# A change to a kernel

A Trainium2 kernel in raw Bass. Each change is traced through the code before it is run; then its result is given, and at the end why.

## The inputs

The reference program's inputs, by name, type and shape:

~~~text
L0_attn_x: float32 [1, 1024, 256]
L0_attn_wq: float32 [2048, 256]
L0_attn_wk: float32 [512, 256]
L0_attn_wv: float32 [512, 256]
L0_attn_wo: float32 [256, 2048]
L0_attn_q_gamma: float32 [128]
L0_attn_k_gamma: float32 [128]
L0_ffn_sw1: float32 [2, 256, 176]
L0_ffn_sb1: float32 [2, 176]
L0_ffn_sw2: float32 [2, 176, 256]
L0_ffn_sb2: float32 [2, 256]
L0_ffn_rw1: float32 [32, 256, 176]
L0_ffn_rb1: float32 [32, 176]
L0_ffn_rw2: float32 [32, 176, 256]
L0_ffn_rb2: float32 [32, 256]
L0_ffn_router_w: float32 [256, 32]
L0_ffn_router_b: float32 [32]
~~~

## The kernel

This version passes the check below. Parts that the changes do not touch are left out, as marked.

~~~python
from contextlib import ExitStack
import concourse.bass as bass
from concourse import mybir
F32 = mybir.dt.float32
F32R = mybir.dt.float32r
U32 = mybir.dt.uint32
ALU = mybir.AluOpType
ACT = mybir.ActivationFunctionType
AX = mybir.AxisListType
P = 128
T, D = 1024, 256
H, KVH, HD = 16, 4, 128
G = H // KVH
NT = T // P
DC = D // P
QB = 512
NB = T // QB
CAP, RMS_EPS, LN_EPS = 50.0, 1e-6, 1e-5
SCALE = HD ** -0.5
NE, NS, HID, TOPK = 32, 2, 176, 6
EROWS = P // NE
NROUTED = HID // EROWS
NSHARED = -(-NS * HID // P)
HEAD_STEPS = (
# ... lines 25 to 30 left out
STEP_WIDTH = (1024, 1024, 512, 1024, 1024)
STEP_MASKS = (((0, 1, 128), (512, 2, 128)), (), ((0, 2, 256),), (), ((0, 1, 128), (512, 2, 128)))
STEP_ADDS = (
# ... lines 34 to 39 left out
NSTEP = len(HEAD_STEPS)
STEPS = G * NSTEP
PAIRS = NB * G
HI_ON_ACT = (1, 3)
HALF = NT // NB
LOOP_START = 10
def last_step(p):
    return NSTEP * (p // NB) + (2, 4)[p % NB]
def pairs(n, lag, end):
    return [p for p in range(NB * end // NSTEP) if last_step(p) + lag == n]
def q_heads(n, lead, end):
    return [j for j in range(2, end // NSTEP) if NSTEP * j - lead == n]
def q_halves(n, leads, end):
    return [(j, b) for b in range(NB) for j in q_heads(n, leads[b], end)]
OUT_UNITS = [(b, d) for b in range(NB) for d in range(DC)]
OUT_STEP = 25
LOOP, LAST = 2 * STEPS, STEPS
def slots(uses):
    return {u: (i % 2, uses[i - 2] if i >= 2 else None) for i, u in enumerate(uses)}
def step_uses(n, end):
    uses = []
    if OUT_STEP <= n < OUT_STEP + len(OUT_UNITS):
        uses.append(("out", n - OUT_STEP))
    if n + 2 < end:
        uses.append(("scores", n + 2))
    uses += [("q", j) for j in q_heads(n, 10, end)]
    return uses
FIRST_USES = [u for k in range(KVH) for u in (("q", k - KVH), ("v", k))] + [("q", 0), ("q", 1), ("scores", 0), ("scores", 1)]
PLAN_FIRST = slots(FIRST_USES + [u for n in range(LOOP_START) for u in step_uses(n, LOOP)])
CARRIED = [("scores", LOOP_START), ("scores", LOOP_START + 1)]
PLAN_LOOP = slots(CARRIED + [u for n in range(LOOP_START, LOOP_START + STEPS) for u in step_uses(n, LOOP)])
PLAN_LAST = slots(CARRIED + [u for n in range(LOOP_START, LOOP_START + STEPS) for u in step_uses(n, LAST)])
# ... lines 72 to 74 left out
    def __init__(self, sem, per_round=1, credit=0, unit=1):
        self.sem, self.per_round, self.credit, self.unit = sem, per_round, credit, unit
    def value(self, g, n):
        return g * (self.per_round * self.unit) + (n + 1 + self.credit) * self.unit
def f32(ap):
    return ap.bitcast(F32)
def split3(stat_hi, stat_lo, move_hi, move_lo):
    return ((stat_hi, move_hi), (stat_lo, move_hi), (stat_hi, move_lo))
ADDS = [(h, i, a) for h in range(LOOP // NSTEP) for i in range(NSTEP) for a in STEP_ADDS[i]]
def last_add(n):
    return max(k for k, (h, i, _) in enumerate(ADDS) if NSTEP * h + i == n)
def attention(nc, kept, dram):
    resT, ident, minus_half = kept["resT"], kept["ident"], kept["minus_half"]
    with ExitStack() as ctx:
        def sb(name, shape, dt=F32):
            return ctx.enter_context(nc.sbuf_tensor(name, shape, dt))
        def signal(name, per_round=1, credit=0, unit=1):
            return Signal(ctx.enter_context(nc.semaphore(name)), per_round, credit, unit)
# ... lines 93 to 103 left out
        q_rinv = sb("q_rinv", [P, NB, HALF])
        q_norm = sb("q_norm", [P, NB, QB])
        qT_hi, qT_lo = sb("qT_hi", [P, 2, T], F32R), sb("qT_lo", [P, 2, T], F32R)
        k_norm = sb("k_norm", [P, KVH, T])
        v_all = sb("v_all", [P, KVH, NT, HD])
# ... lines 109 to 112 left out
        prob_hi, prob_lo = sb("prob_hi", [P, 2, 1024], F32R), sb("prob_lo", [P, 2, 1024], F32R)
        prob_sum = sb("prob_sum", [P, 2, NB, QB])
        inv_sum = sb("inv_sum", [P, NB, HALF])
        o_raw = sb("o_raw", [P, NB, QB])
        o_norm = sb("o_norm", [P, NB, QB])
        oT_hi, oT_lo = sb("oT_hi", [P, G, T], F32R), sb("oT_lo", [P, G, T], F32R)
        wkv_raw = [capped[:, n, :].rearrange("p (c k) -> p c k", c=DC) for n in range(2)]
        wkv_hi = [oT_hi[:, n, :].rearrange("p (c k) -> p c k", c=DC) for n in range(2)]
        wkv_lo = [oT_lo[:, n, :].rearrange("p (c k) -> p c k", c=DC) for n in range(2)]
        psum = ctx.enter_context(nc.psum_tensor("psum_attn", [P, 8, 512], F32))
        slot = [psum[:, 2 * s:2 * s + 2, :].rearrange("p b c -> p (b c)") for s in range(2)]
        o_ps = [psum[:, 4 + b, :] for b in range(NB)]
        x_ps = [psum[:, 6 + b, :] for b in range(NB)]
        def norm_ps(j, b):
            return (o_ps if j in (1, -1, -3) else x_ps)[b]
        def square_of(j):
            return prob[:, 0, :] if j in (1, -1, -3) else q_square[:]
        def raw_of(j):
            return prob[:, 1, :] if j in (1, -1, -3) else q_raw[:]
# ... lines 132 to 150 left out
        q_normed = signal("q_normed", NB * G, credit=NB * KVH)
        q_hi_done = signal("q_hi_done", NB * G)
        q_split = signal("q_split", NB * G)
        k_hi_done, k_split = signal("k_hi_done", NB), signal("k_split", NB)
        v_hi_done, v_split = signal("v_hi_done", NB), signal("v_split", NB)
# ... lines 156 to 158 left out
        masked = signal("masked", 3 * G)
        hi_act = signal("hi_act", len(HI_ON_ACT) * G)
        hi_dve = signal("hi_dve", (NSTEP - len(HI_ON_ACT)) * G)
        prob_split = signal("prob_split", STEPS)
        added = signal("added", len(ADDS) // 2)
        weighted = signal("weighted", STEPS)
        sums_done = signal("sums_done", PAIRS)
# ... lines 166 to 168 left out
        o_normed = signal("o_normed", PAIRS)
        o_hi_done = signal("o_hi_done", PAIRS)
        o_split = signal("o_split", PAIRS)
        out_projected = signal("out_projected", len(OUT_UNITS))
        res_added = signal("res_added", len(OUT_UNITS))
        def hi_event(n):
            h, i = divmod(n, NSTEP)
            if i in HI_ON_ACT:
                return hi_act, h * len(HI_ON_ACT) + HI_ON_ACT.index(i)
            rest = [j for j in range(NSTEP) if j not in HI_ON_ACT]
            return hi_dve, h * len(rest) + rest.index(i)
        def mask_event(n):
            return 3 * (n // NSTEP) + (n % NSTEP) // 2
        def q_dst(j, b):
            return k_norm[:, j + KVH, b * QB:(b + 1) * QB] if j < 0 else q_norm[:, b, :]
        block = ctx.enter_context(nc.Block())
        @block.sync
        def _(sp):
            sp.dma_start(resT[:], dram["xT"]).then_inc(x_in.sem, 16)
            for n in range(2):
                sp.dma_start(wkv_raw[n], dram["wkv"][n]).then_inc(wkv_in[n].sem, 16)
            sp.dma_start(gammas[:], dram["gammas"]).then_inc(gammas_in.sem, 16)
            sp.dma_start(wq_raw[:], dram["wq"][0]).then_inc(wq_in.sem, 16)
            with sp.Fori(0, KVH - 1) as g:
                sp.wait_ge(wo_split.sem, wo_split.value(g, -1))
                sp.dma_start(wo_raw[:], dram["wo"][g]).then_inc(wo_in.sem, 16)
                sp.wait_ge(wq_split.sem, wq_split.value(g, 0))
                sp.dma_start(wq_raw[:], dram["wq"][g + 1]).then_inc(wq_in.sem, 16)
            sp.wait_ge(wo_split.sem, wo_split.value(KVH - 1, -1))
            sp.dma_start(wo_raw[:], dram["wo"][KVH - 1]).then_inc(wo_in.sem, 16)
        @block.gpsimd
        def _(pool):
            nc.gpsimd.memset(ones[:], 1.0).then_inc(consts.sem, 1)
            nc.gpsimd.memset(minus_half[:], -0.5).then_inc(consts.sem, 1)
            nc.gpsimd.memset(ident[:], 0.0).then_inc(consts.sem, 1)
            nc.gpsimd.memset(causal[:], 1.0).then_inc(consts.sem, 1)
            pool.wait_ge(consts.sem, consts.value(0, 3))
            nc.gpsimd.affine_select(out=ident[:], in_=ident[:], compare_op=ALU.not_equal, fill=1.0, base=0,
                                    pattern=[[-1, P]], channel_multiplier=1).then_inc(consts.sem, 1)
            nc.gpsimd.affine_select(out=causal[:], in_=causal[:], compare_op=ALU.is_ge, fill=0.0, base=0,
                                    pattern=[[0, 2], [1, P]], channel_multiplier=-1).then_inc(consts.sem, 1)
            pool.wait_ge(consts.sem, consts.value(0, 5))
            def inverse_rms(g, j, b):
                pool.wait_ge(q_var_done.sem, q_var_done.value(g, NB * j + b))
                nc.gpsimd.tensor_tensor(q_rinv[:, b, :], q_var[:, b, :], minus_half[:, 0:HALF],
                                        ALU.pow).then_inc(q_rinv_done.sem, 1)
            def step(g, n, end):
                if n < end and STEP_MASKS[n % NSTEP]:
                    pool.wait_ge(exp_done.sem, exp_done.value(g, n))
                    for first, blocks, stride in STEP_MASKS[n % NSTEP]:
                        part = prob[:, n % 2, first:first + blocks * stride].rearrange(
                            "p (b c) -> p b c", b=blocks)[:, :, 0:P]
                        last = nc.gpsimd.tensor_tensor(part, part, causal[:, 0:blocks, :], ALU.mult)
                    last.then_inc(masked.sem, 1)
                for j, b in q_halves(n, (7, 5), end):
                    inverse_rms(g, j, b)
            for j in range(-KVH, 2):
                for b in range(NB):
                    inverse_rms(0, j, b)
            for n in range(LOOP_START):
                step(0, n, LOOP)
            with pool.Fori(0, KVH - 1) as g:
                for n in range(LOOP_START, LOOP_START + STEPS):
                    step(g, n, LOOP)
            for n in range(LOOP_START, LOOP_START + STEPS):
                step(KVH - 1, n, LAST)
        @block.scalar
        def _(act):
            act.wait_ge(x_in.sem, x_in.value(0, 0))
            nc.scalar.activation(xT_hi[:], resT[:], ACT.Copy).then_inc(x_hi_done.sem, 1)
            act.wait_ge(wkv_in[1].sem, wkv_in[1].value(0, 0))
            nc.scalar.activation(wkv_hi[1], wkv_raw[1], ACT.Copy).then_inc(wkv_hi_done[1].sem, 1)
            act.wait_ge(gammas_in.sem, gammas_in.value(0, 0))
            def wq_hi_half(g, r):
                act.wait_ge(wq_in.sem, wq_in.value(g, r))
                if r > 0:
                    act.wait_ge(q_projected.sem, q_projected.value(g, G * r - 1))
                nc.scalar.activation(wq_hi[:], wq_raw[:], ACT.Copy).then_inc(wq_hi_done.sem, 1)
            def k_hi(g, r, b):
                cols = slice(b * QB, (b + 1) * QB)
                src = k_norm[:, r, cols] if isinstance(g, int) and g == 0 and r == 0 else k_norm[:, bass.ds(g + r, 1), cols]
                nc.scalar.activation(kT_hi[:, cols], src, ACT.Copy).then_inc(k_hi_done.sem, 1)
            def v_hi_half(g, r, b):
                tiles = slice(b * HALF, (b + 1) * HALF)
                src = v_all[:, r, tiles, :] if isinstance(g, int) and g == 0 and r == 0 else v_all[:, bass.ds(g + r, 1), tiles, :]
                nc.scalar.activation(v_hi[:, tiles, :], src, ACT.Copy).then_inc(v_hi_done.sem, 1)
            def leave_slot(g, j, plan):
                s, _ = plan["q", j]
                act.wait_ge(q_projected.sem, q_projected.value(g, j))
                before = j - 2 if j < 2 else j - 1
                if before >= -KVH:
                    act.wait_ge(q_summed.sem, q_summed.value(g, NB * before + NB - 1))
                nc.scalar.activation(square_of(j), slot[s], ACT.Square).then_inc(q_squared.sem, 1)
                if before >= -KVH:
                    act.wait_ge(q_normed.sem, q_normed.value(g, NB * before + NB - 1))
                gamma = gammas[:, 1:2] if j < 0 else gammas[:, 0:1]
                nc.scalar.activation(raw_of(j), slot[s], ACT.Copy, scale=gamma).then_inc(q_copied.sem, 1)
            def q_hi(g, j, b):
                act.wait_ge(q_normed.sem, q_normed.value(g, NB * j + b))
                nc.scalar.activation(qT_hi[:, j % 2, b * QB:(b + 1) * QB], q_norm[:, b, :],
                                     ACT.Copy).then_inc(q_hi_done.sem, 1)
            def step(g, n, end, plan):
                if n == LOOP_START and end == LOOP:
                    wq_hi_half(g, 1)
                for j in q_heads(n, 7, end):
                    leave_slot(g, j, plan)
                if n < end:
                    s, w = n % 2, STEP_WIDTH[n % NSTEP]
                    act.wait_ge(scored.sem, scored.value(g, n))
                    nc.scalar.activation(capped[:, s, 0:w], slot[plan["scores", n][0]][:, 0:w], ACT.Tanh,
                                         scale=SCALE / CAP).then_inc(tanh_done.sem, 1)
                    act.wait_ge(tanh_done.sem, tanh_done.value(g, n))
                    if n >= 2:
                        act.wait_ge(added.sem, added.value(g, last_add(n - 2)))
                    nc.scalar.activation(prob[:, s, 0:w], capped[:, s, 0:w], ACT.Exp,
                                         scale=CAP).then_inc(exp_done.sem, 1)
                    if n % NSTEP in HI_ON_ACT:
                        act.wait_ge(exp_done.sem, exp_done.value(g, n))
                        if n >= 2:
                            act.wait_ge(weighted.sem, weighted.value(g, n - 2))
                        nc.scalar.activation(prob_hi[:, s, 0:w], prob[:, s, 0:w], ACT.Copy).then_inc(hi_act.sem, 1)
                if n in (STEPS - 2, STEPS - 1) and end == LOOP:
                    k_hi(g, 1, n - (STEPS - 2))
                if n in (STEPS, STEPS + 1) and end == LOOP:
                    act.wait_ge(weighted.sem, weighted.value(g, n - 2))
                    v_hi_half(g, 1, n - STEPS)
                for p in pairs(n, 2, end):
                    act.wait_ge(weighted.sem, weighted.value(g, last_step(p)))
                    if p >= NB:
                        act.wait_ge(o_normed.sem, o_normed.value(g, p - NB))
                    nc.scalar.activation(o_raw[:, p % NB, :], o_ps[p % NB], ACT.Copy).then_inc(o_copied.sem, 1)
                for j, b in q_halves(n, (4, 2), end):
                    q_hi(g, j, b)
                for p in pairs(n, 6, end):
                    h, b = divmod(p, NB)
                    act.wait_ge(o_normed.sem, o_normed.value(g, p))
                    if p >= PAIRS:
                        act.wait_ge(out_projected.sem, out_projected.value(g, DC * b + DC - 1))
                    nc.scalar.activation(oT_hi[:, h % G, b * QB:(b + 1) * QB], o_norm[:, b, :],
                                         ACT.Copy).then_inc(o_hi_done.sem, 1)
                if n == LOOP_START + 2:
                    act.wait_ge(wo_in.sem, wo_in.value(g, 0))
                    nc.scalar.activation(wo_hi[:], wo_raw[:], ACT.Copy).then_inc(wo_hi_done.sem, 1)
            for j in range(-KVH, 2):
                leave_slot(0, j, PLAN_FIRST)
                if j < 0:
                    i = j + KVH
                    act.wait_ge(v_projected.sem, v_projected.value(0, i))
                    nc.scalar.activation(
                        v_all[:, :, 2 * i:2 * i + 2, :].rearrange("p g t c -> p t g c"),
                        slot[PLAN_FIRST["v", i][0]].rearrange("p (t g c) -> p t g c", t=2, g=KVH),
                        ACT.Copy).then_inc(v_copied.sem, 1)
                if j == -KVH:
# ... lines 322 to 331 left out
            for n in range(LOOP_START):
                step(0, n, LOOP, PLAN_FIRST)
            with act.Fori(0, KVH - 1) as g:
                for n in range(LOOP_START, LOOP_START + STEPS):
                    step(g, n, LOOP, PLAN_LOOP)
            for n in range(LOOP_START, LOOP_START + STEPS):
                step(KVH - 1, n, LAST, PLAN_LAST)
        @block.vector
        def _(dve):
            dve.sem_inc(wo_split.sem, 1)
            def lo(out, whole, hi):
                return nc.vector.tensor_tensor(out, whole, f32(hi), ALU.subtract)
            dve.wait_ge(wkv_in[0].sem, wkv_in[0].value(0, 0))
            nc.vector.tensor_copy(wkv_hi[0], wkv_raw[0]).then_inc(wkv_hi_done[0].sem, 1)
            dve.wait_ge(wkv_hi_done[0].sem, wkv_hi_done[0].value(0, 0))
            lo(wkv_lo[0], wkv_raw[0], wkv_hi[0]).then_inc(wkv_split[0].sem, 1)
            dve.wait_ge(x_hi_done.sem, x_hi_done.value(0, 0))
            lo(xT_lo[:], resT[:], xT_hi[:]).then_inc(x_lo_done.sem, 1)
            dve.wait_ge(wkv_hi_done[1].sem, wkv_hi_done[1].value(0, 0))
            lo(wkv_lo[1], wkv_raw[1], wkv_hi[1]).then_inc(wkv_split[1].sem, 1)
            def wq_lo_half(g, r):
                dve.wait_ge(wq_hi_done.sem, wq_hi_done.value(g, r))
                lo(wq_lo[:], wq_raw[:], wq_hi[:]).then_inc(wq_split.sem, 1)
            def k_lo(g, r, b):
                cols = slice(b * QB, (b + 1) * QB)
                src = k_norm[:, r, cols] if isinstance(g, int) and g == 0 and r == 0 else k_norm[:, bass.ds(g + r, 1), cols]
                dve.wait_ge(k_hi_done.sem, k_hi_done.value(g, NB * r + b))
                lo(kT_lo[:, cols], src, kT_hi[:, cols]).then_inc(k_split.sem, 1)
            def v_lo_half(g, r, b):
                tiles = slice(b * HALF, (b + 1) * HALF)
                src = v_all[:, r, tiles, :] if isinstance(g, int) and g == 0 and r == 0 else v_all[:, bass.ds(g + r, 1), tiles, :]
                dve.wait_ge(v_hi_done.sem, v_hi_done.value(g, NB * r + b))
                lo(v_lo[:, tiles, :], src, v_hi[:, tiles, :]).then_inc(v_split.sem, 1)
            def mean_square(g, j, b):
                dve.wait_ge(q_summed.sem, q_summed.value(g, NB * j + b))
                if j > -KVH:
                    dve.wait_ge(q_rinv_done.sem, q_rinv_done.value(g, NB * (j - 1) + b))
                nc.vector.tensor_scalar(q_var[:, b, :], norm_ps(j, b)[:, 0:HALF], 1.0 / HD, RMS_EPS, ALU.mult,
                                        ALU.add).then_inc(q_var_done.sem, 1)
            def normalise_q(g, j, b):
                dve.wait_ge(q_spread.sem, q_spread.value(g, NB * j + b))
                dve.wait_ge(q_copied.sem, q_copied.value(g, j))
                nc.vector.tensor_tensor(q_dst(j, b), raw_of(j)[:, b * QB:(b + 1) * QB], norm_ps(j, b),
                                        ALU.mult).then_inc(q_normed.sem, 1)
            def q_lo(g, j, b):
                dve.wait_ge(q_hi_done.sem, q_hi_done.value(g, NB * j + b))
                cols = slice(b * QB, (b + 1) * QB)
                lo(qT_lo[:, j % 2, cols], q_norm[:, b, :], qT_hi[:, j % 2, cols]).then_inc(q_split.sem, 1)
            def step(g, n, end, plan):
                if n == LOOP_START and end == LOOP:
                    wq_lo_half(g, 1)
                for p in pairs(n, 5, end):
                    b = p % NB
                    dve.wait_ge(spread.sem, spread.value(g, p))
                    dve.wait_ge(o_copied.sem, o_copied.value(g, p))
                    if p >= NB:
                        dve.wait_ge(o_hi_done.sem, o_hi_done.value(g, p - NB))
                    nc.vector.tensor_tensor(o_norm[:, b, :], o_raw[:, b, :], x_ps[b], ALU.mult).then_inc(o_normed.sem, 1)
                h, i = divmod(n, NSTEP)
                s, w = n % 2, STEP_WIDTH[i]
                if n < end:
                    if STEP_MASKS[i]:
                        dve.wait_ge(masked.sem, masked.value(g, mask_event(n)))
                    if n >= 2:
                        dve.wait_ge(weighted.sem, weighted.value(g, n - 2))
                    if i not in HI_ON_ACT:
                        nc.vector.tensor_copy(prob_hi[:, s, 0:w], prob[:, s, 0:w]).then_inc(hi_dve.sem, 1)
                    hi_done, event = hi_event(n)
                    dve.wait_ge(hi_done.sem, hi_done.value(g, event))
                    lo(prob_lo[:, s, 0:w], prob[:, s, 0:w], prob_hi[:, s, 0:w]).then_inc(prob_split.sem, 1)
                if n in (STEPS - 2, STEPS - 1) and end == LOOP:
                    k_lo(g, 1, n - (STEPS - 2))
                if OUT_STEP < n <= OUT_STEP + len(OUT_UNITS):
                    u = n - OUT_STEP - 1
                    b, d = OUT_UNITS[u]
                    cols = slice(b * QB, (b + 1) * QB)
                    dve.wait_ge(out_projected.sem, out_projected.value(g, u))
                    nc.vector.tensor_tensor(resT[:, d, cols], resT[:, d, cols], slot[plan["out", u][0]][:, 0:QB],
                                            ALU.add).then_inc(res_added.sem, 1)
                for j, b in q_halves(n, (6, 4), end):
                    normalise_q(g, j, b)
                for j, b in q_halves(n, (7, 5), end):
                    mean_square(g, j, b)
                if n < end:
                    for k, (head, at, (b, (c0, c1), first, second)) in enumerate(ADDS):
                        if NSTEP * head + at != n:
                            continue
                        to = prob_sum[:, h % 2, b, c0:c1]
                        one = prob[:, s, first:first + c1 - c0]
                        if second is None:
                            dve.wait_ge(added.sem, added.value(g, k - 1))
                            add = nc.vector.tensor_tensor(to, to, one, ALU.add)
                        else:
                            if h >= 2:
                                dve.wait_ge(sums_done.sem, sums_done.value(g, NB * (h - 2) + b))
                            if second == "copy":
                                add = nc.vector.tensor_copy(to, one)
                            else:
                                add = nc.vector.tensor_tensor(to, one, prob[:, s, second:second + c1 - c0], ALU.add)
                        add.then_inc(added.sem, 1)
                for p in pairs(n, 3, end):
                    dve.wait_ge(sums_done.sem, sums_done.value(g, p))
                    nc.vector.reciprocal(inv_sum[:, p % NB, :], x_ps[p % NB][:, 0:HALF]).then_inc(inv_done.sem, 1)
                for j, b in q_halves(n, (3, 2), end):
                    q_lo(g, j, b)
                for p in pairs(n, 7, end):
                    h, b = divmod(p, NB)
                    cols = slice(b * QB, (b + 1) * QB)
                    dve.wait_ge(o_hi_done.sem, o_hi_done.value(g, p))
                    lo(oT_lo[:, h % G, cols], o_norm[:, b, :], oT_hi[:, h % G, cols]).then_inc(o_split.sem, 1)
                if n in (STEPS, STEPS + 1) and end == LOOP:
                    v_lo_half(g, 1, n - STEPS)
                if n == LOOP_START + 3:
                    dve.wait_ge(wo_hi_done.sem, wo_hi_done.value(g, 0))
                    lo(wo_lo[:], wo_raw[:], wo_hi[:]).then_inc(wo_split.sem, 1)
            for j in range(-KVH, 2):
                for b in range(NB):
                    mean_square(0, j, b)
                if j == -KVH:
                    wq_lo_half(0, 0)
                for b in range(NB):
                    normalise_q(0, j, b)
                    if j >= 0:
                        q_lo(0, j, b)
                if j == -1:
                    for b in range(NB):
                        k_lo(0, 0, b)
                        v_lo_half(0, 0, b)
            for n in range(LOOP_START):
                step(0, n, LOOP, PLAN_FIRST)
            with dve.Fori(0, KVH - 1) as g:
                for n in range(LOOP_START, LOOP_START + STEPS):
                    step(g, n, LOOP, PLAN_LOOP)
            for n in range(LOOP_START, LOOP_START + STEPS):
                step(KVH - 1, n, LAST, PLAN_LAST)
        @block.tensor
        def _(pe):
            pe.wait_ge(consts.sem, consts.value(0, 5))
            pe.wait_ge(x_lo_done.sem, x_lo_done.value(0, 0))
            def accumulate(out, passes, first=True, final=True):
                for j, (stationary, moving) in enumerate(passes):
                    mm = nc.tensor.matmul(out, stationary, moving, start=first and j == 0,
                                          stop=final and j == len(passes) - 1, skip_group_check=True)
                return mm
            def take_slot(g, use, plan):
                s, before = plan[use]
                if before is not None:
                    kind, i = before
                    if kind == "scores":
                        pe.wait_ge(tanh_done.sem, tanh_done.value(g, i))
                    elif kind == "q":
                        pe.wait_ge(q_copied.sem, q_copied.value(g, i))
                    elif kind == "v":
                        pe.wait_ge(v_copied.sem, v_copied.value(g, i))
                    else:
                        pe.wait_ge(res_added.sem, res_added.value(g, i))
                return slot[s]
            def project_q(g, j, plan):
                out = take_slot(g, ("q", j), plan)
                if j < 0:
                    w_hi, w_lo, head = wkv_hi[0], wkv_lo[0], slice((j + KVH) * HD, (j + KVH + 1) * HD)
                    pe.wait_ge(wkv_split[0].sem, wkv_split[0].value(0, 0))
                else:
                    w_hi, w_lo, head = wq_hi, wq_lo, slice(j % G * HD, (j % G + 1) * HD)
                    pe.wait_ge(wq_split.sem, wq_split.value(g, j // G))
                for b in range(NB):
                    cols = slice(b * QB, (b + 1) * QB)
                    mm = accumulate(out[:, cols], [x for c in range(DC) for x in split3(
                        w_hi[:, c, head], w_lo[:, c, head], xT_hi[:, c, cols], xT_lo[:, c, cols])])
                mm.then_inc(q_projected.sem, 1)
            def project_v(i):
                out = take_slot(0, ("v", i), PLAN_FIRST)
                pe.wait_ge(wkv_split[1].sem, wkv_split[1].value(0, 0))
                for t in range(2):
                    tok = slice((2 * i + t) * P, (2 * i + t + 1) * P)
                    mm = accumulate(out[:, t * 512:(t + 1) * 512], [x for c in range(DC) for x in split3(
                        xT_hi[:, c, tok], xT_lo[:, c, tok], wkv_hi[1][:, c, :], wkv_lo[1][:, c, :])])
                mm.then_inc(v_projected.sem, 1)
            def sum_squares(g, j, b):
                pe.wait_ge(q_squared.sem, q_squared.value(g, j))
                if j >= 3:
                    pe.wait_ge(o_normed.sem, o_normed.value(g, NB * (j - 3) + b))
                elif j > 1 - KVH:
                    pe.wait_ge(q_normed.sem, q_normed.value(g, NB * (j - 2) + b))
                for i in range(HALF):
                    tok = slice(b * QB + i * P, b * QB + (i + 1) * P)
                    mm = nc.tensor.matmul(norm_ps(j, b)[:, i:i + 1], square_of(j)[:, tok], ones[:, 0:1], start=True, stop=True)
                mm.then_inc(q_summed.sem, 1)
            def spread_columns(out, columns):
                for i in range(HALF):
                    mm = nc.tensor.transpose(out[:, i * P:(i + 1) * P], columns[:, i:i + 1].broadcast_to([P, P]), ident[:])
                return mm
            def spread_rms(g, j, b):
                pe.wait_ge(q_rinv_done.sem, q_rinv_done.value(g, NB * j + b))
                spread_columns(norm_ps(j, b), q_rinv[:, b, :]).then_inc(q_spread.sem, 1)
            def score(g, n, plan):
                h, i = divmod(n, NSTEP)
                out = take_slot(g, ("scores", n), plan)
                pe.wait_ge(q_split.sem, q_split.value(g, NB * h + (i >= 1)))
                if h % G == 0 and i in (0, 2):
                    pe.wait_ge(k_split.sem, k_split.value(g, NB * (h // G) + (i == 2)))
                for b, kt, col, w in HEAD_STEPS[i]:
                    keys = slice(kt * P, (kt + 1) * P)
                    queries = slice((b + 1) * QB - w, (b + 1) * QB)
                    mm = accumulate(out[:, col:col + w], split3(
                        kT_hi[:, keys], kT_lo[:, keys], qT_hi[:, h % 2, queries], qT_lo[:, h % 2, queries]))
                mm.then_inc(scored.sem, 1)
            def weigh(g, n):
                h, i = divmod(n, NSTEP)
                s = n % 2
                pe.wait_ge(prob_split.sem, prob_split.value(g, n))
                if h % G == 0 and i in (0, 2):
                    pe.wait_ge(v_split.sem, v_split.value(g, NB * (h // G) + (i == 2)))
                for b, kt, col, w in HEAD_STEPS[i]:
                    p = NB * h + b
                    if kt == 0:
                        if p >= NB:
                            pe.wait_ge(o_copied.sem, o_copied.value(g, p - NB))
                        else:
                            pe.wait_ge(q_normed.sem, q_normed.value(g, NB + b))
                    mm = accumulate(o_ps[b][:, QB - w:QB], split3(
                        v_hi[:, kt, :], v_lo[:, kt, :], prob_hi[:, s, col:col + w], prob_lo[:, s, col:col + w]),
                        first=kt == 0, final=n == last_step(p))
                mm.then_inc(weighted.sem, 1)
            def sum_keys(g, p, end):
                h, b = divmod(p, NB)
                pe.wait_ge(added.sem, added.value(g, last_add(last_step(p))))
                if h + 2 < end // NSTEP:
                    pe.wait_ge(q_normed.sem, q_normed.value(g, NB * (h + 2) + b))
                elif p >= NB:
                    pe.wait_ge(o_normed.sem, o_normed.value(g, p - NB))
                for i in range(HALF):
                    mm = nc.tensor.matmul(x_ps[b][:, i:i + 1], prob_sum[:, h % 2, b, i * P:(i + 1) * P], ones[:, 0:1],
                                          start=True, stop=True)
                mm.then_inc(sums_done.sem, 1)
            def project_out(g, u, plan):
                b, d = OUT_UNITS[u]
                out = take_slot(g, ("out", u), plan)
                pe.wait_ge(wo_split.sem, wo_split.value(g, 0))
                pe.wait_ge(o_split.sem, o_split.value(g, NB * (G - 1) + b))
                cols, feats = slice(b * QB, (b + 1) * QB), slice(d * P, (d + 1) * P)
                accumulate(out[:, 0:QB], [x for h in range(G) for x in split3(
                    wo_hi[:, h, feats], wo_lo[:, h, feats], oT_hi[:, h, cols], oT_lo[:, h, cols])]
                ).then_inc(out_projected.sem, 1)
            def step(g, n, end, plan):
                for kind, i in step_uses(n, end):
                    if kind == "out":
                        project_out(g, i, plan)
                    elif kind == "scores":
                        score(g, i, plan)
                    else:
                        project_q(g, i, plan)
                for j, b in q_halves(n, (7, 5), end):
                    spread_rms(g, j, b)
                for p in pairs(n, 2, end):
                    sum_keys(g, p, end)
                if n < end:
                    weigh(g, n)
                for j, b in q_halves(n, (9, 7), end):
                    sum_squares(g, j, b)
                for p in pairs(n, 3, end):
                    pe.wait_ge(inv_done.sem, inv_done.value(g, p))
                    spread_columns(x_ps[p % NB], inv_sum[:, p % NB, :]).then_inc(spread.sem, 1)
# ... lines 595 to 615 left out
def experts(nc, kept, dram):
    resT, ident, minus_half = kept["resT"], kept["ident"], kept["minus_half"]
    NSTEPS = NSHARED + 1 + NROUTED
    GATES = NSHARED
    FIRST, LAST = GATES + 3, NSTEPS - 2
    ROUNDS = (LAST - FIRST) // 2
    assert FIRST % 2 == 0 and (LAST - FIRST) % 2 == 0
    def w1_tile(step):
        assert step != GATES
        return step - 1 if step > GATES else step
    def w1_load(step):
        return sum(1 for x in range(step % 2, step, 2) if x != GATES)
    with ExitStack() as ctx:
        def sb(name, shape, dt=F32):
            return ctx.enter_context(nc.sbuf_tensor(name, shape, dt))
        def signal(name, per_round=1, credit=0, unit=1):
            return Signal(ctx.enter_context(nc.semaphore(name)), per_round, credit, unit)
# ... lines 633 to 668 left out
        psum = ctx.enter_context(nc.psum_tensor("psum_moe", [P, 8, 512], F32))
        yT = [[psum[:, NB * d + b, :] for b in range(NB)] for d in range(DC)]
        slot = [psum[:, 4 + 2 * s:6 + 2 * s, :].rearrange("p b c -> p (b c)") for s in range(2)]
        norm_in = [psum[:, 4 * k:4 * k + 4, :].rearrange("p b (i c) -> p (b i) c", c=D) for k in range(2)]
        logits_ps = psum[:, 0, 0:NT * NE].rearrange("p (i e) -> p i e", i=NT)
# ... lines 674 to 705 left out
        def _(sp):
            def load(g, step):
                s = step % 2
                if step != GATES:
                    if step >= 2:
                        before = step - 2 if step - 2 != GATES else step - 4
                        sp.wait_ge(w1_split.sem, w1_split.value(g, w1_tile(before)))
                    sp.dma_start(w1_raw[:, s], dram["w1"][2 * g + w1_tile(step)]).then_inc(w1_in[s].sem, 16)
                if step >= 2:
                    sp.wait_ge(w2_split.sem, w2_split.value(g, step - 2))
                sp.dma_start(w2_raw[:, s], dram["w2"][2 * g + step]).then_inc(w2_in[s].sem, 16)
# ... lines 717 to 728 left out
            for b in range(NB):
                tiles = slice(b * HALF, (b + 1) * HALF)
                sp.wait_ge(normed.sem, normed.value(1, (b + 1) * HALF - 1))
                sp.dma_start(out[:, tiles, :], result[:, tiles, :]).then_inc(stored.sem, 16)
            sp.wait_ge(stored.sem, stored.value(0, NB - 1))
        @block.gpsimd
        def _(pool):
            nc.gpsimd.iota(expert_id[:], pattern=[[1, NE]], base=0, channel_multiplier=0,
                           allow_small_or_imprecise_dtypes=True).then_inc(expert_id_done.sem, 1)
            for k in range(2):
                pool.wait_ge(norm_var.sem, norm_var.value(k, 0))
                nc.gpsimd.tensor_tensor(rstd[:, k, :], var_eps[:, k, :], minus_half[:],
                                        ALU.pow).then_inc(norm_rstd.sem, 1)
        @block.scalar
        def _(act):
            for u in range(NB * DC):
# ... lines 745 to 747 left out
                act.wait_ge(x1_turned.sem, x1_turned.value(0, u))
                nc.scalar.activation(x1T_hi[:, d, cols], turned, ACT.Copy).then_inc(x1_hi_done.sem, 1)
                nc.scalar.activation(x1T[:, d, cols], turned, ACT.Copy).then_inc(x1_copied.sem, 1)
            act.wait_ge(small_in.sem, small_in.value(0, 3))
            def relu(g, step):
                s = step % 2
                act.wait_ge(upped.sem, upped.value(g, step))
                if step >= 2:
                    act.wait_ge(gate_done.sem, gate_done.value(g, step - 2))
                if step == GATES:
                    nc.scalar.activation(gatesT[:], slot[s], ACT.Copy).then_inc(relu_done.sem, 1)
                else:
                    t = w1_tile(step) if step < FIRST or step >= LAST + 1 else bass.ds(2 * g + w1_tile(step), 1)
                    bias = b1[:, t:t + 1] if isinstance(t, int) else b1[:, t]
                    nc.scalar.activation(hidden[:, s, :], slot[s], ACT.Relu, bias=bias).then_inc(relu_done.sem, 1)
            def hi(g, step):
                s = step % 2
                act.wait_ge(gate_done.sem, gate_done.value(g, step))
                if step >= 2:
                    act.wait_ge(downed.sem, downed.value(g, step - 2))
                nc.scalar.activation(h_hi[:, s, :], gated[:, s, :], ACT.Copy).then_inc(h_hi_done.sem, 1)
# ... lines 769 to 784 left out
        def _(dve):
            def statistics(k):
                for i in range(NT):
                    dve.wait_ge(norm_turned.sem, norm_turned.value(k, i | 1))
                    nc.vector.bn_stats(stats[:, k, i, :], norm_in[k][:, i, :]).then_inc(norm_stats.sem, 1)
                for i in range(NT):
                    dve.wait_ge(norm_stats.sem, norm_stats.value(k, i))
                    nc.vector.bn_aggr(mean_var[:, k, i, :], stats[:, k, i, :]).then_inc(norm_mean.sem, 1)
                dve.wait_ge(norm_mean.sem, norm_mean.value(k, NT - 1))
                nc.vector.tensor_scalar(var_eps[:, k, :], mean_var[:, k, :, 1], LN_EPS, None,
                                        ALU.add).then_inc(norm_var.sem, 1)
            def normalise(k, to):
                dve.wait_ge(norm_rstd.sem, norm_rstd.value(k, 0))
                for i in range(NT):
                    nc.vector.tensor_scalar(to[:, i, :], norm_in[k][:, i, :], mean_var[:, k, i, 0:1],
                                            rstd[:, k, i:i + 1], ALU.subtract, ALU.mult).then_inc(normed.sem, 1)
            def split_w1(g, step):
                s = step % 2
                t = w1_tile(step)
                dve.wait_ge(w1_in[s].sem, w1_in[s].value(g, w1_load(step)))
                if step >= 2:
                    dve.wait_ge(upped.sem, upped.value(g, step - 2))
                nc.vector.tensor_copy(w1_hi[:, s], w1_raw[:, s]).then_inc(w1_hi_done.sem, 1)
                dve.wait_ge(w1_hi_done.sem, w1_hi_done.value(g, t))
                nc.vector.tensor_tensor(w1_lo[:, s], w1_raw[:, s], f32(w1_hi[:, s]), ALU.subtract).then_inc(w1_split.sem, 1)
            def split_w2(g, step):
                s = step % 2
                dve.wait_ge(w2_in[s].sem, w2_in[s].value(g, step // 2))
                if step >= 2:
                    dve.wait_ge(downed.sem, downed.value(g, step - 2))
                nc.vector.tensor_copy(w2_hi[:, s], w2_raw[:, s]).then_inc(w2_hi_done.sem, 1)
                dve.wait_ge(w2_hi_done.sem, w2_hi_done.value(g, step))
                nc.vector.tensor_tensor(w2_lo[:, s], w2_raw[:, s], f32(w2_hi[:, s]), ALU.subtract).then_inc(w2_split.sem, 1)
            def hidden_step(g, step):
                s = step % 2
# ... lines 820 to 830 left out
                dve.wait_ge(h_hi_done.sem, h_hi_done.value(g, step))
                nc.vector.tensor_tensor(h_lo[:, s, :], gated[:, s, :], f32(h_hi[:, s, :]), ALU.subtract).then_inc(h_split.sem, 1)
            statistics(0)
            split_w1(0, 0)
            normalise(0, x1)
            split_w1(0, 1)
            for u in range(NB * DC):
# ... lines 838 to 840 left out
                nc.vector.tensor_tensor(x1T_lo[:, d, cols], slot[b][:, d * QB:(d + 1) * QB], f32(x1T_hi[:, d, cols]),
                                        ALU.subtract).then_inc(x1_split.sem, 1)
            dve.wait_ge(small_in.sem, small_in.value(0, 3))
            nc.vector.tensor_tensor(shared_b2_sum[:], shared_b2[:, 0, :], shared_b2[:, 1, :], ALU.add).then_inc(bias_done.sem, 1)
            dve.wait_ge(bias_done.sem, bias_done.value(0, 0))
            nc.vector.tensor_scalar(shared_b2_mean[:], shared_b2_sum[:], 1.0 / NS, None, ALU.mult).then_inc(bias_done.sem, 1)
            dve.wait_ge(logits_done.sem, logits_done.value(0, 0))
            nc.vector.tensor_tensor(logits[:], logits_ps, router_b[:].unsqueeze(1).broadcast_to([P, NT, NE]),
                                    ALU.add).then_inc(routed.sem, 1)
            dve.wait_ge(routed.sem, routed.value(0, 0))
            for i in range(NT):
# ... lines 852 to 854 left out
            nc.vector.tensor_tensor(below_max[:], logits[:], top8[:, :, 0:1].broadcast_to([P, NT, NE]),
                                    ALU.subtract).then_inc(below_max_done.sem, 1)
            for i in range(NT):
                last = nc.vector.max_index(top_id[:, i, :], top8[:, i, :], logits[:, i, :])
# ... lines 859 to 872 left out
            dve.wait_ge(routed.sem, routed.value(0, 6))
            nc.vector.tensor_reduce(weight_sum[:], kept_weight[:], AX.X, ALU.add).then_inc(routed.sem, 1)
            dve.wait_ge(routed.sem, routed.value(0, 7))
            nc.vector.reciprocal(weight_inv[:], weight_sum[:]).then_inc(routed.sem, 1)
# ... lines 877 to 890 left out
            for b in range(NB):
                for d in range(DC):
                    cols = slice(b * QB, (b + 1) * QB)
                    nc.vector.scalar_tensor_tensor(out=outT[:, d, cols], in0=yT[d][b], scalar=shared_b2_mean[:, d:d + 1],
                                                   in1=x1T[:, d, cols], op0=ALU.add,
                                                   op1=ALU.add).then_inc(res_done.sem, 1)
            statistics(1)
            normalise(1, result)
        @block.tensor
        def _(pe):
            def turn_for_norm(k, src, i):
                tok = slice(i * P, (i + 1) * P)
                for d in range(DC):
                    mm = nc.tensor.transpose(norm_in[k][:, i, d * P:(d + 1) * P], src[:, d, tok], ident[:])
                mm.then_inc(norm_turned.sem, 1)
# ... lines 906 to 928 left out
            def down(g, step):
                s = step % 2
                pe.wait_ge(h_split.sem, h_split.value(g, step))
                for d in range(DC):
                    feats = slice(d * P, (d + 1) * P)
                    for b in range(NB):
                        cols = slice(b * QB, (b + 1) * QB)
                        for j, (stationary, moving) in enumerate(split3(
                                w2_hi[:, s, feats], w2_lo[:, s, feats], h_hi[:, s, cols], h_lo[:, s, cols])):
                            mm = nc.tensor.matmul(yT[d][b], stationary, moving, start=step == 0 and j == 0,
                                                  stop=step == NSTEPS - 1 and j == 2, skip_group_check=True)
                mm.then_inc(downed.sem, 1)
# ... lines 941 to 976 left out
def layer(nc, dram):
    with ExitStack() as ctx:
        kept = {
            "resT": ctx.enter_context(nc.sbuf_tensor("resT", [P, DC, T], F32)),
            "ident": ctx.enter_context(nc.sbuf_tensor("ident", [P, P], F32)),
            "minus_half": ctx.enter_context(nc.sbuf_tensor("minus_half", [P, NT], F32)),
        }
        attention(nc, kept, dram)
        experts(nc, kept, dram)
# ... lines 986 to 989 left out
    def by_round(w, rounds):
        return w.T.reshape(DC, P, rounds, -1).transpose(2, 1, 0, 3)
# ... lines 992 to 1012 left out
def kernel(**inputs):
# ... lines 1014 to 1018 left out
    for name, a in laid_out(inputs).items():
        arrays[f"in_{name}"] = np.ascontiguousarray(a)
        dram[name] = nc.dram_tensor(f"in_{name}", a.shape, F32, kind="ExternalInput").ap()
    dram["out"] = nc.dram_tensor("out_x", (T, D), F32, kind="ExternalOutput").ap()
# ... lines 1023 to 1026 left out
~~~

## The check

Each version is built for the chip and then run in the instruction-level simulator with its race detector on. The run must end, and the outputs must be finite and agree with the reference within bounds. A version can fail by a data race, a semaphore race, a deadlock, NaN or inf, wrong values, a read of memory that it has not written, or a refusal by the build. The simulator fills memory that was never written with NaN and refuses most reads of bytes that still belong to an earlier tile.

## Change 1, to the kernel above

~~~diff
--- before.py
+++ after.py
@@ -212,6 +212,12 @@
                 pool.wait_ge(q_var_done.sem, q_var_done.value(g, NB * j + b))
                 nc.gpsimd.tensor_tensor(q_rinv[:, b, :], q_var[:, b, :], minus_half[:, 0:HALF],
                                         ALU.pow).then_inc(q_rinv_done.sem, 1)
+            def lo(out, whole, hi):
+                return nc.gpsimd.tensor_tensor(out, whole, f32(hi), ALU.subtract)
+            def q_lo(g, j, b):
+                pool.wait_ge(q_hi_done.sem, q_hi_done.value(g, NB * j + b))
+                cols = slice(b * QB, (b + 1) * QB)
+                lo(qT_lo[:, j % 2, cols], q_norm[:, b, :], qT_hi[:, j % 2, cols]).then_inc(q_split.sem, 1)
             def step(g, n, end):
                 if n < end and STEP_MASKS[n % NSTEP]:
                     pool.wait_ge(exp_done.sem, exp_done.value(g, n))
@@ -222,9 +228,19 @@
                     last.then_inc(masked.sem, 1)
                 for j, b in q_halves(n, (7, 5), end):
                     inverse_rms(g, j, b)
+                for j, b in q_halves(n, (3, 2), end):
+                    q_lo(g, j, b)
+                for p in pairs(n, 7, end):
+                    h, b = divmod(p, NB)
+                    cols = slice(b * QB, (b + 1) * QB)
+                    pool.wait_ge(o_hi_done.sem, o_hi_done.value(g, p))
+                    lo(oT_lo[:, h % G, cols], o_norm[:, b, :], oT_hi[:, h % G, cols]).then_inc(o_split.sem, 1)
             for j in range(-KVH, 2):
                 for b in range(NB):
                     inverse_rms(0, j, b)
+            for j in range(2):
+                for b in range(NB):
+                    q_lo(0, j, b)
             for n in range(LOOP_START):
                 step(0, n, LOOP)
             with pool.Fori(0, KVH - 1) as g:
@@ -371,21 +387,21 @@
             def normalise_q(g, j, b):
                 dve.wait_ge(q_spread.sem, q_spread.value(g, NB * j + b))
                 dve.wait_ge(q_copied.sem, q_copied.value(g, j))
+                if j > 0:
+                    dve.wait_ge(q_split.sem, q_split.value(g, NB * (j - 1) + b))
                 nc.vector.tensor_tensor(q_dst(j, b), raw_of(j)[:, b * QB:(b + 1) * QB], norm_ps(j, b),
                                         ALU.mult).then_inc(q_normed.sem, 1)
-            def q_lo(g, j, b):
-                dve.wait_ge(q_hi_done.sem, q_hi_done.value(g, NB * j + b))
-                cols = slice(b * QB, (b + 1) * QB)
-                lo(qT_lo[:, j % 2, cols], q_norm[:, b, :], qT_hi[:, j % 2, cols]).then_inc(q_split.sem, 1)
             def step(g, n, end, plan):
                 if n == LOOP_START and end == LOOP:
                     wq_lo_half(g, 1)
+                for j, b in q_halves(n, (6, 4), end):
+                    normalise_q(g, j, b)
                 for p in pairs(n, 5, end):
                     b = p % NB
                     dve.wait_ge(spread.sem, spread.value(g, p))
                     dve.wait_ge(o_copied.sem, o_copied.value(g, p))
                     if p >= NB:
-                        dve.wait_ge(o_hi_done.sem, o_hi_done.value(g, p - NB))
+                        dve.wait_ge(o_split.sem, o_split.value(g, p - NB))
                     nc.vector.tensor_tensor(o_norm[:, b, :], o_raw[:, b, :], x_ps[b], ALU.mult).then_inc(o_normed.sem, 1)
                 h, i = divmod(n, NSTEP)
                 s, w = n % 2, STEP_WIDTH[i]
@@ -408,8 +424,6 @@
                     dve.wait_ge(out_projected.sem, out_projected.value(g, u))
                     nc.vector.tensor_tensor(resT[:, d, cols], resT[:, d, cols], slot[plan["out", u][0]][:, 0:QB],
                                             ALU.add).then_inc(res_added.sem, 1)
-                for j, b in q_halves(n, (6, 4), end):
-                    normalise_q(g, j, b)
                 for j, b in q_halves(n, (7, 5), end):
                     mean_square(g, j, b)
                 if n < end:
@@ -432,13 +446,6 @@
                 for p in pairs(n, 3, end):
                     dve.wait_ge(sums_done.sem, sums_done.value(g, p))
                     nc.vector.reciprocal(inv_sum[:, p % NB, :], x_ps[p % NB][:, 0:HALF]).then_inc(inv_done.sem, 1)
-                for j, b in q_halves(n, (3, 2), end):
-                    q_lo(g, j, b)
-                for p in pairs(n, 7, end):
-                    h, b = divmod(p, NB)
-                    cols = slice(b * QB, (b + 1) * QB)
-                    dve.wait_ge(o_hi_done.sem, o_hi_done.value(g, p))
-                    lo(oT_lo[:, h % G, cols], o_norm[:, b, :], oT_hi[:, h % G, cols]).then_inc(o_split.sem, 1)
                 if n in (STEPS, STEPS + 1) and end == LOOP:
                     v_lo_half(g, 1, n - STEPS)
                 if n == LOOP_START + 3:
@@ -451,8 +458,6 @@
                     wq_lo_half(0, 0)
                 for b in range(NB):
                     normalise_q(0, j, b)
-                    if j >= 0:
-                        q_lo(0, j, b)
                 if j == -1:
                     for b in range(NB):
                         k_lo(0, 0, b)
~~~

### Trace

1. Hunks.
 - Pool gains `lo` and `q_lo`: it reads q_norm and qT_hi, writes qT_lo, waits q_hi_done, increments q_split.
 - Pool's `step` gains `q_lo` at leads (3, 2) and the oT_lo subtraction at lag 7, which increments o_split. The prologue gains `q_lo(0, 0..1, b)` after all the `inverse_rms` calls.
 - `normalise_q` waits q_split of head j-1 when j > 0. DVE loses `q_lo`.
 - In DVE's `step`, `normalise_q` moves to the front. The o_norm writer waits o_split instead of o_hi_done.
 - DVE's old `normalise_q` place, its oT_lo block and its prologue `q_lo` go.

2. Operands and names. The new subtractions read and write only SBUF: q_norm, o_norm, qT and oT. GpSimd cannot access PSUM, as the Trainium skill's page "PSUM — Partial Sum Buffer" says, and none of these operands is there. Shapes stay [128, 512]. `f32(hi)` is the module helper. The outputs are F32R, which Pool did not write before in the printed lines. DVE's form had the same operands; the Trainium skill states no bar to an F32R elementwise output on GpSimd, but it does not grant one either. Some doubt stays.

3. Counts of q_split. Is the order of increments still the order of values? The prologue gives (0,0), (0,1), (1,0), (1,1): 1 to 4. In steps, b=0 comes at n=5j-3 and b=1 at n=5j-2: j=2 at 7 and 8 gives 5 and 6; j=3 at 12 and 13 gives 7 and 8. In loop trip g, n=10..29 covers j=3 to 6, values 8g+7 to 8g+14, and the next trip starts at 8g+15. The last pass, with end 20, gives only j=3: 31 and 32. Pool is the only incrementer left, so no foreign increment can meet these waits.

4. Counts of o_split. `pairs(n, 7, end)` gives p=0 at n=9 (last step 2), p=1 at 11, p=2 at 14, up to p=8 at 29. p=8 has value 8g+9, which is p=0 of the next round. The series is unbroken and in p order on Pool.

5. Does Pool read q_norm after DVE has written it? Pool waits `q_hi_done.value(g, NB*j+b)`. ACT's `q_hi` waited `q_normed.value(g, NB*j+b)` before reading that half. The chain DVE, ACT, Pool covers q_norm, and qT_hi comes with it. For o_norm the chain is o_normed, then o_hi_done. Both reads are ordered.

6. May DVE overwrite q_norm while Pool reads? The new wait is `q_split.value(g, NB * (j - 1) + b)`. For j=1 it wants 1 and 2, the reads of head 0; for j=3, b=1 in trip g it wants 8g+6, the read of head 2, half 1. It also covers ACT's read, since Pool waited q_hi_done first. Head 0 needs none, because j < 0 writes k_norm. For o_norm, `o_split.value(g, p - NB)` covers both readers. p=0 and p=1 outside the first round: n=7 lies before the loop, where p=0 is the first ever; p=1 also first appears at n=9, before the loop. In the loop p starts at 2. Covered.

7. May Pool overwrite qT_lo while PE reads it for head j-2? Its last score is 5j-6. ACT's `q_hi(j, 0)` runs at step 5j-4 after `act.wait_ge(scored.sem, scored.value(g, n))`, a later score on PE, where matmuls complete in program order. Pool inherits this through q_hi_done, so the removed DVE waits are not missed.

8. oT_lo against `project_out` of the previous round. For p=8, n=29, ACT's oT_hi write waited `out_projected` of the last unit of b=0. For p=1, in the next trip, ACT writes at n=10 after the wait for score 10; PE issued that score at step 28 behind unit 3, the last. Pool inherits both through o_hi_done. The alias wkv_lo is last read by projections before head 0's scores, so it is ordered too.

9. Does the moved `normalise_q` upset x_ps? Per bank b the order is o_norm(j-3), sum_squares(j), spread_rms(j), normalise(j), sum_keys(j-2). Each handover keeps its own wait: `sum_squares` waits o_normed of j-3, `sum_keys` waits q_normed of h+2. The move can make q_normed earlier but removes no wait between engines. The two banks are separate, so no bank conflict opens.

10. Can the move deadlock? The shared step is n=5j-6: normalise(j,0) now stands before o_norm of (j-3, b=1). For j=4, n=14: normalise(4,0) needs spread_rms(4,0), PE step 13, and o_norm p=3 follows. PE step 13 ends with sum_squares(4,1), which waits o_normed(3). spread_rms comes earlier within that PE step, so DVE is fed before PE blocks. The rest: q_rinv(4,0) from Pool step 13, q_copied(4) from ACT step 13, q_split(3,0) from Pool step 12. No cycle. At n=16, normalise(4,1) needs PE step 15, and PE's sum_keys at 16 waits for it before `weigh`; DVE no longer needs anything from step 16 first.

11. Can Pool's new waits hold back masks in a circle? At n=18, `q_lo(4,1)` waits ACT's q_hi at the same step 18. ACT there needs score 18 (PE step 16), weighted(16) and q_normed(4,1), which is DVE step 16. None needs Pool's mask 19. At n=24 the p=6 subtraction waits ACT step 23; at n=26 p=7 waits ACT step 25. `project_out` at PE steps 25 and 27 wants these, and score 26, issued at PE step 24, is already past. The ring stays open.

12. Prologue. normalise(0,1,b) waits for Pool's q_lo(0,0,b), which Pool reaches only after `inverse_rms(0, 1, 1)`. DVE issues both mean_square(0,1,b) before normalise(0,1,0), so that is met. The danger would be PE scoring head 0 before sum_squares(0,1): q_split(0) would then wait on q_summed(1). PE's prologue is in left-out lines 595 to 615 and ACT's q_hi calls there are within 322 to 331. `FIRST_USES` puts q 1 before scores 0, but does not place sum_squares. This cannot be settled from what is printed.

13. Other removed DVE waits. mean_square still waits q_rinv_done for q_var; q_rinv is rewritten only after DVE passed q_spread of the previous head. k_lo, v_lo and wo_lo have their own waits. The new subtractions read each Pool core's own partitions, so the core-to-core hazard among Pool instructions does not arise.

14. Weighing. No printed line gives a fault. The riskiest new access is DVE's overwrite of q_norm under Pool's slower read, closed by `dve.wait_ge(q_split.sem, q_split.value(g, NB * (j - 1) + b))`. Left over are a possible prologue deadlock in unseen PE lines and the F32R output on Pool. The forecast is a pass.

Verdict before the run: it passes the check (chance of passing: 83 in 100).

### Result

The version deadlocked.

~~~text
DeadlockException: Deadlock detected!
simulate(): machine quiescent with 6 timeline(s) still parked — deadlock:
  Core 0: DVE waits for PE, PE waits for DVE.
  The program has branches, so an instruction said to be still to come may never run.
  Core 0: DVE is stuck at I-1587 (EventSemaphore, just before kernel.py:392): q_spread (Sem125) is 21 and must be >= 22. PE I-2441 (Matmult, kernel.py:527) adds 1 on each pass of its loop, and PE is stuck in that loop at I-2972; 8 more instructions would add to it.
  Core 0: PE is stuck at I-2972 (EventSemaphore, just before kernel.py:478): res_added (Sem150) is 0 and must be >= 1. DVE I-1600 (TensorTensor, kernel.py:425) would add 1, but comes 7 instructions after I-1587, where DVE is stuck; 7 more instructions would add to it.
  Core 0: ACT is stuck at I-821 (RegisterAlu, just before kernel.py:277): q_projected (Sem119) is 11 and must be >= 12. PE I-2434 (Matmult, kernel.py:478) adds 1 on each pass of its loop, and PE is stuck in that loop at I-2972; 3 more instructions would add to it.
  Core 0: SP is stuck at I-4353 (FusedRegOps, just before kernel.py:194): wo_split (Sem116) is 2 and must be >= 3. DVE I-1276 (TensorTensor, kernel.py:359) adds 1 on each pass of its loop, and DVE is stuck in that loop at I-1587; 1 more instruction would add to it.
  Core 0: PL is stuck at I-295 (TensorTensor, kernel.py:213): q_var_done (Sem123) is 22 and must be >= 23. DVE I-1190 (TensorScalarPtr, kernel.py:385) adds 1 on each pass of its loop, and DVE is stuck in that loop at I-1587; 8 more instructions would add to it.
~~~

## Trying a fix

DVE waits for q_spread 22. With NB * G = 8 per round and likely q_normed's credit of 8, that is j=6, b=1 in round 0: normalise_q at DVE step 26, now the step's first act. PE issues spread_rms(6, 1) at step 25, after that step's uses: out 0, scores 27, q 7. Slots alternate, so q 7 takes the slot of out 0 and waits for res_added 1. DVE's resT add for u=0 also stands in step 26, now behind normalise_q. Each engine thus waits for the other; ACT's q_projected 12 is q 7. Moving the loop to the front set this off. A repair must put the add before normalise_q. The old place does so, and the new q_split and o_split waits remain. The other normalise_q steps meet no such pair.

~~~diff
--- before.py
+++ after.py
@@ -395,6 +395,4 @@
                 if n == LOOP_START and end == LOOP:
                     wq_lo_half(g, 1)
-                for j, b in q_halves(n, (6, 4), end):
-                    normalise_q(g, j, b)
                 for p in pairs(n, 5, end):
                     b = p % NB
@@ -425,4 +423,6 @@
                     nc.vector.tensor_tensor(resT[:, d, cols], resT[:, d, cols], slot[plan["out", u][0]][:, 0:QB],
                                             ALU.add).then_inc(res_added.sem, 1)
+                for j, b in q_halves(n, (6, 4), end):
+                    normalise_q(g, j, b)
                 for j, b in q_halves(n, (7, 5), end):
                     mean_square(g, j, b)
~~~

At DVE step 26 the add needs only out 0, which PE has already issued, so res_added rises, q 7 is projected and spread_rms(6, 1) follows. The later place puts normalise_q behind masks and weigh(n - 2). Pool's q_lo(4, 1) at step 18 needs ACT step 18 and DVE step 16, neither of which needs a later mask. The waits that protect q_norm and o_norm are unchanged. Some risk remains in F32R on Pool and in left-out lines. Chance of passing: 90 in 100.

The patched version passed the check.

The pass confirms that `normalise_q` behind the `res_added` block breaks the cycle; the patched version was not run on a chip. The patch cures the fault and adds no wait. The try's "must" was too strong: putting the add first on DVE is one repair, and changing what PE issues first in step 25 could break the same cycle, though no run tried it. It gives up the early place of `normalise_q`, while both subtractions stay on Pool. The credit taken for q_spread was a guess, since its declaration is left out. No run tested the new q_split and o_split waits alone.

## Why change 1 failed

An engine parked at a wait reaches nothing behind it, so an increment must not stand behind a wait whose producer first needs that increment. Here that need runs through `take_slot` and `PLAN_LOOP`. Before the change, DVE's program order alone protected these lines: the `resT` add stood in front of `normalise_q` in the same step.

A chip would likely hang too: the Trainium skill's page "Debugging Trainium Hangs" counts unsatisfiable semaphore waits among hang causes.

The trace in hindsight. Step 10 asked the right question, "Can the move deadlock?", but worked only n=14 before it wrote "No cycle.", and only n=16 after it. From step 25 on, `project_out` joins the slot rotation. Writing out `step_uses(25, LOOP)` with its slots, and the DVE step that `OUT_STEP < n` gives the matching add, would have shown the circle.

Step 11 reached "PE steps 25 and 27" but checked only the o_split of the new subtractions, never the res_added wait, so "The ring stays open" was too wide. Step 1 noted the move to the front without listing which DVE instructions it overtakes. Step 12 looked for a deadlock in the prologue, which did not show in either run. Step 14 said "No printed line gives a fault", which was false: the printed loop held it. The counts in steps 3 and 4 recount correctly, and step 6's reader waits are kept in the patched version, which passed.

To carry over. When a wait is moved earlier on an in-order engine, list each increment it now precedes and trace whether the producer of the awaited increment needs it first, in every step where the wait occurs. Steps where the other engine's slot rotation changes, here those with output units, need their own trace.
